# A change to a kernel

A Trainium2 kernel in Tile. Each change is traced through the code before it is run; then its result is given, and at the end why.

## The inputs

The reference program's inputs, by name, type and shape:

~~~text
x: float32 [16, 128, 256]
cond_1: float32 [16, 1]
itok_B_0_7: int32 [16]
L0_cond_Wq: float32 [256, 256]
L0_cond_Wk: float32 [256, 256]
L0_cond_Wv: float32 [256, 256]
L0_cond_Wo: float32 [256, 256]
L0_attn_W_qkv: float32 [256, 8192]
L0_attn_W_z: float32 [256, 4096]
L0_attn_W_b: float32 [256, 32]
L0_attn_W_a: float32 [256, 32]
L0_attn_conv_w: float32 [8192, 4]
L0_attn_dt_bias: float32 [32]
L0_attn_A_log: float32 [32]
L0_attn_norm_w: float32 [128]
L0_attn_W_out: float32 [4096, 256]
L0_cond2_Wg: float32 [256, 1024]
L0_cond2_Wu: float32 [256, 1024]
L0_cond2_Wd: float32 [1024, 256]
L0_cond2_Ag: float32 [8, 256, 16]
L0_cond2_Bg: float32 [8, 16, 1024]
L0_cond2_Au: float32 [8, 256, 16]
L0_cond2_Bu: float32 [8, 16, 1024]
L0_cond2_Ad: float32 [8, 1024, 16]
L0_cond2_Bd: float32 [8, 16, 256]
L0_ffn_gate_w: float32 [256, 768]
L0_ffn_up_w: float32 [256, 768]
L0_ffn_down_w: float32 [768, 256]
L0_ffn_gate_scale: float32 [768]
L0_ffn_up_scale: float32 [768]
L0_ffn_down_scale: float32 [256]
~~~

## The kernel

This version passes the check below. Parts that the changes do not touch are left out, as marked.

~~~python
from contextlib import ExitStack
import concourse.bass as bass
import concourse.tile as tile
from concourse import mybir
from concourse._compat import with_exitstack
from concourse.masks import make_causal_mask, make_identity
F32 = mybir.dt.float32
I32 = mybir.dt.int32
AF = mybir.ActivationFunctionType
ALU = mybir.AluOpType
AX = mybir.AxisListType
PSUM = bass.MemoryType.PSUM
P = 128
NB = 16
S = 128
D = 256
NT = NB * S
ND = D // P
NG = 4
GS = NB // NG
GT = GS * S
NH = 16
HD = 16
NK = 16
NV = 32
KEY = NK * P
C = 64
HALVES = (slice(0, C), slice(C, P))
NP = 2 * GS
BL = 32
BLOCKS = tuple(slice(BL * b, BL * (b + 1)) for b in range(P // BL))
NU = BL // NP
# ... lines 33 to 37 left out
def merge(*lists):
    steps = [((i + 0.5) / len(ls), n, f) for n, ls in enumerate(lists) for i, f in enumerate(ls)]
    for _, _, f in sorted(steps, key=lambda t: t[:2]):
        f()
@with_exitstack
def tile_adaln_attn_ffn(
    ctx: ExitStack,
    tc: tile.TileContext,
    x, xT, prec, itok, wqT, wkT, wvT, woT,
    w_qkv, w_z, w_b, w_a, conv_w, dt_bias, a_log, norm_w, w_out,
    wg, wu, wd, ag, bg, au, bu, ad, bd,
    gate_w, up_w, down_w, gate_s, up_s, down_s,
    out,
):
    nc = tc.nc
# ... lines 53 to 58 stand in the diff
        G.memset(t, value)
        return t
    ident = const.tile([P, P], F32, name="ident")
# ... lines 62 to 87 stand in the diff
        p1 = st.enter_context(tc.tile_pool(name="p1", bufs=2))
        ps_a = st.enter_context(tc.tile_pool(name="ps_a", bufs=2, space=PSUM))
        ps_s = st.enter_context(tc.tile_pool(name="ps_s", bufs=3, space=PSUM))
        ps_t = st.enter_context(tc.tile_pool(name="ps_t", bufs=2, space=PSUM))
        ps_o = st.enter_context(tc.tile_pool(name="ps_o", bufs=1, space=PSUM))
        xT_sb = w1.tile([P, ND, NT], F32, name="xT_sb")
        wq_sb = w1.tile([P, ND, D], F32, name="wq_sb")
        wk_sb = w1.tile([P, ND, D], F32, name="wk_sb")
        wv_sb = w1.tile([P, ND, D], F32, name="wv_sb")
# ... lines 97 to 104 stand in the diff
        nc.sync.dma_start(out=xT_sb[:, :, 0:GT], in_=xTv[:, :, 0:GT])
        nc.sync.dma_start(out=wv_sb, in_=wvT.rearrange("(c p) e -> p c e", p=P))
        nc.scalar.dma_start(out=pr, in_=prec.rearrange("b o -> (b o)").partition_broadcast(P))
        nc.sync.dma_start(out=wo_sb, in_=woT.rearrange("(c p) e -> p c e", p=P))
        for g in range(1, NG):
            nc.sync.dma_start(out=xT_sb[:, :, g * GT : (g + 1) * GT], in_=xTv[:, :, g * GT : (g + 1) * GT])
        nc.sync.dma_start(out=wba[:, :, 0:NV], in_=w_b.rearrange("(c p) h -> p c h", p=P))
        nc.sync.dma_start(out=wba[:, :, NV:], in_=w_a.rearrange("(c p) h -> p c h", p=P))
        nc.scalar.dma_start(out=dtb, in_=dt_bias.partition_broadcast(P))
        nc.scalar.dma_start(out=nega, in_=a_log.partition_broadcast(P))
        V.tensor_scalar(pr, pr, 4.0, 0.25, ALU.min, ALU.mult)
        grp = {}
        def project(g):
            d = grp[g] = {}
            qT = d["q"] = p1.tile([P, ND, GT], F32, name="qT", tag="qT")
            kT = d["k"] = p1.tile([P, ND, GT], F32, name="kT", tag="kT")
            vt = d["v"] = p1.tile([P, GS, D], F32, name="vt", tag="vt")
            d["oT"] = p1.tile([P, ND, GT], F32, name="oT", tag="oT")
            def qk(w, dst, e):
                ps = ps_a.tile([P, GT], F32, name="ps_qk", tag="a")
                for c in range(ND):
                    T.matmul(ps, lhsT=w[:, c, e * P : (e + 1) * P], rhs=xT_sb[:, c, g * GT : (g + 1) * GT],
                             start=c == 0, stop=c == ND - 1)
                A.copy(dst[:, e, :], ps)
            def vproj(i):
                ps = ps_a.tile([P, 2, D], F32, name="ps_v", tag="a")
                for j in range(2):
                    t0 = g * GT + (2 * i + j) * S
                    for c in range(ND):
                        T.matmul(ps[:, j, :], lhsT=xT_sb[:, c, t0 : t0 + S], rhs=wv_sb[:, c, :],
                                 start=c == 0, stop=c == ND - 1)
                V.tensor_copy(vt[:, 2 * i : 2 * i + 2, :], ps)
            return (
                [lambda e=e: qk(wq_sb, qT, e) for e in range(ND)]
                + [lambda e=e: qk(wk_sb, kT, e) for e in range(ND)]
                + [lambda i=i: vproj(i) for i in range(GS // 2)]
            )
        HB = P // HD
        unit = {}
        def front(b, e):
# ... lines 145 to 151 left out
            def scores(n):
# ... lines 153 to 155 left out
                V.scalar_tensor_tensor(out=d["s"][:, 4 * n : 4 * n + 4, :], in0=ps, scalar=pr[:, b : b + 1],
                                       in1=causal[:, None, :].to_broadcast([P, 4, S]),
                                       op0=ALU.mult, op1=ALU.add)
            def soft():
                s = d["s"]
                mx = p1.tile([P, HB], F32, name="mx", tag="mx")
                V.tensor_reduce(out=mx, in_=s, axis=AX.X, op=ALU.max)
                G.tensor_tensor(s, s, mx[:, :, None].to_broadcast([P, HB, S]), ALU.subtract)
                A.activation(s, s, AF.Exp)
            def total():
                sm = p1.tile([P, HB], F32, name="sm", tag="sm")
                d["r"] = p1.tile([P, HB], F32, name="rs", tag="rs")
                V.tensor_reduce(out=sm, in_=d["s"], axis=AX.X, op=ALU.add)
                V.reciprocal(d["r"], sm)
            return [expand, lambda: scores(0), lambda: scores(1), soft, total]
        def back(b, e):
            g, i = divmod(b, GS)
            d = unit[b, e]
            def turn(n):
                if n == 0:
                    d["pT"] = p1.tile([P, HB, S], F32, name="pT", tag="pT")
                    d["po"] = ps_o.tile([P, HB, HD], F32, name="ps_o", tag="o")
                ps = ps_t.tile([P, 4, S], F32, name="ps_pt", tag="t")
                for j in range(4):
                    T.transpose(ps[:, j, :], d["s"][:, 4 * n + j, :], ident)
                A.copy(d["pT"][:, 4 * n : 4 * n + 4, :], ps)
            def weigh(n):
                for j in range(4 * n, 4 * n + 4):
                    c0 = e * P + j * HD
                    T.matmul(d["po"][:, j, :], lhsT=d["pT"][:, j, :], rhs=grp[g]["v"][:, i, c0 : c0 + HD],
                             start=True, stop=True)
            def place():
                ot = p1.tile([P, HB, HD], F32, name="ot", tag="ot")
                V.tensor_tensor(ot, d["po"], d["r"][:, :, None].to_broadcast([P, HB, HD]), ALU.mult)
                d["ot"] = ot
            def turn_out():
                ps = ps_t.tile([P, P], F32, name="ps_ot", tag="t")
                T.transpose(ps, d["ot"].rearrange("p h d -> p (h d)"), ident)
                V.tensor_copy(grp[g]["oT"][:, e, i * S : (i + 1) * S], ps)
                del unit[b, e]
# ... lines 196 to 207 stand in the diff
            lists = []
            if n < len(units):
                lists.append(front(*units[n]))
            if n:
                lists.append(back(*units[n - 1]))
            g, k = divmod(n, GS * ND)
            if k == 4 and g + 1 < NG:
                lists.append(project(g + 1))
            if k == 1 and g:
# ... lines 217 to 258 stand in the diff
        G.memset(Ws[i], 0.0)
        Ts.append(c2.tile([C, NP, C], F32, name=f"T{i}", tag=f"T{i}"))
        G.memset(Ts[i], 0.0)
# ... lines 262 to 268 stand in the diff
        nc.sync.dma_start(out=w[:, :, 0, :], in_=qkv[:, :, kh * P : (kh + 1) * P])
# ... lines 270 to 295 stand in the diff
            V.scalar_tensor_tensor(out=cv[:, :, sh:], in0=psv[:, :, : S - sh],
                                   scalar=cw[:, col, 3 - sh : 4 - sh], in1=cv[:, :, sh:],
                                   op0=ALU.mult, op1=ALU.add)
        return cv
    def keys(u):
        kh, g = u
        d = un[u] = {}
        def qk(j):
            if j == 0:
                d["kq"] = pa.tile([P, GS, 2, S], F32, name="kq", tag="kq", bufs=2)
            cv = conv(g, w_qk[u], 1 - j, NK + kh if j == 0 else kh)
# ... lines 307 to 342 stand in the diff
            ps = ps_m.tile([P, 2, 2, S], F32, name="ps_kq", tag="m")
            for j in range(2):
                s = 2 * n + j
                T.matmul(ps[:, j, :, :], lhsT=d["kq"][:, s, 0, :], rhs=d["kq"][:, s, :, :],
                         start=True, stop=True)
            dec = d["aT"][:, 4 * n : 4 * n + 4, :].rearrange("p (s h) t -> p s h t", h=2)
            for j, name in enumerate(("bT", "aT")):
                V.tensor_tensor(d[name][:, 4 * n : 4 * n + 4, :].rearrange("p (s h) t -> p s h t", h=2),
                                ps[:, :, j : j + 1, :].to_broadcast([P, 2, 2, S]), dec, ALU.mult)
        def diagonal():
            if k == 0:
                batch[index[u] // NU] = {"D": pa.tile([P, BL, BL], F32, name="diag", tag="diag")}
# ... lines 355 to 361 stand in the diff
        st_ = {}
        def begin():
            Z = st_["Z"] = pa.tile([P, 4 * HB8], F32, name="lanes", tag="lanes")
            X = st_["X"] = pa.tile([P, 4 * HB8], F32, name="inv", tag="inv")
            G.memset(X, 0.0)
            G.memset(X[:, 0 : BL * (BL + 1)].rearrange("p (i j) -> p i j", j=BL + 1)[:, :, 0], 1.0)
            V.transpose(out=Z[:, 0 : BL * BL], in_=bt["D"].rearrange("p i q -> p (i q)"))
        def product(name):
            return pa.tile([P, 2048], F32, name="prod", tag="prod")
        def row(r):
            Z4 = st_["Z"].rearrange("p (s q) -> p s q", q=HB8)
            X4 = st_["X"].rearrange("p (s q) -> p s q", q=HB8)
            t = product("row")[:, 0 : 4 * r * r].rearrange("p (s c j) -> p s c j", s=4, c=r)
            V.tensor_tensor(t, Z4[:, :, r * BL : r * BL + r][:, :, None, :].to_broadcast([P, 4, r, r]),
                            X4[:, :, 0 : r * BL].rearrange("p s (j k) -> p s k j", k=BL)[:, :, 0:r, :], ALU.mult)
# ... lines 377 to 385 stand in the diff
            if not second:
                st_["G"] = pa.tile([P, 2, 8, 8], F32, name="gm", tag="gm")
            for m in range(2):
                o = 16 * m
                if second:
                    times(t[:, m], grid(st_["X"], o + 8, o + 16, o + 8, o + 16), st_["G"][:, m])
                else:
                    times(t[:, m], grid(st_["Z"], o + 8, o + 16, o, o + 8), grid(st_["X"], o, o + 8, o, o + 8))
            if second:
                for m in range(2):
                    o = 16 * m
                    V.tensor_reduce(out=grid(st_["X"], o + 8, o + 16, o, o + 8), in_=t[:, m], axis=AX.X,
                                    op=ALU.add, negate=True)
            else:
                V.tensor_reduce(out=st_["G"], in_=t, axis=AX.X, op=ALU.add)
        def merge16(second, part):
            X, Z = st_["X"], st_["Z"]
            if not second:
                if part == 0:
                    st_["G2"] = pa.tile([P, 16, 16], F32, name="gm2", tag="gm2")
# ... lines 406 to 418 stand in the diff
            bt["U"] = pc.tile([P, BL, BL], F32, name="Uc", tag="Uc", bufs=2)
            bt["T"] = pc.tile([P, BL, BL], F32, name="Tc", tag="Tc", bufs=2)
            V.transpose(out=bt["T"].rearrange("p q j -> p j q"), in_=X.rearrange("p i j -> p j i"))
            V.transpose(out=bt["U"].rearrange("p q i -> p i q"), in_=X)
        return ([begin] + [lambda r=r: row(r) for r in range(1, 8)] + [lambda: merge8(False), lambda: merge8(True)]
                + [lambda p=p: merge16(False, p) for p in range(2)] + [lambda p=p: merge16(True, p) for p in range(2)]
                + [end])
    def mergers(u):
        d = un[u]
        k = index[u] % NU
        bt = batch[index[u] // NU]
        W, Tt = Ws[index[u] % 2], Ts[index[u] % 2]
        U1, T1 = bt["U"][:, NP * k : NP * (k + 1), :], bt["T"][:, NP * k : NP * (k + 1), :]
        def place():
            d["W"] = W
            for b in BLOCKS:
                G.tensor_copy(W[b, :, b], U1[b])
            for b in BLOCKS[:2]:
                G.tensor_copy(Tt[b, :, b], T1[b])
        def lower():
            d["M"] = pc.tile([P, NP, BL], F32, name="Mi", tag="Mi")
            ps = [ps_l.tile([P, NP, BL], F32, name="ps_lo", tag="l") for _ in range(2)]
            for p in range(NP):
                for h in range(2):
                    a, b = BLOCKS[2 * h], BLOCKS[2 * h + 1]
# ... lines 444 to 450 stand in the diff
                for h in range(2):
                    a, b = BLOCKS[2 * h], BLOCKS[2 * h + 1]
                    T.matmul(ps[h][a, p, :], lhsT=d["M"][b, p, :], rhs=U1[b, p, :], start=True, stop=True)
            for h in range(2):
                a, b = BLOCKS[2 * h], BLOCKS[2 * h + 1]
                A.copy(W[a, :, b], ps[h][a])
        def grow_t():
            a, b = BLOCKS[:2]
            ps = ps_l.tile([P, NP, BL], F32, name="ps_tl", tag="l")
            for p in range(NP):
                T.matmul(ps[b, p, :], lhsT=U1[b, p, :], rhs=d["M"][b, p, :], start=True, stop=True)
            V.tensor_copy(Tt[b, :, a], ps[b])
        def last():
            lo, hi = HALVES
            d["M2"] = pc.tile([P, NP, C], F32, name="M2", tag="M2", bufs=1)
            ps = ps_l.tile([P, NP, C], F32, name="ps_lv", tag="l")
            for p in range(NP):
                T.matmul(ps[hi, p, :], lhsT=d["bT"][lo, p, hi], rhs=Tt[:, p, :], start=True, stop=True)
            A.activation(d["M2"][hi], ps[hi], AF.Copy, scale=-1.0)
        def last_u():
            lo, hi = HALVES
            ps = ps_l.tile([P, NP, C], F32, name="ps_lu", tag="l")
            for p in range(NP):
                T.matmul(ps[lo, p, :], lhsT=d["M2"][hi, p, :], rhs=W[hi, p, hi], start=True, stop=True)
            A.copy(W[lo, :, hi], ps[lo])
        return [place, lower, grow_t, grow, last, last_u]
    def values(u):
        kh, g = u
        d = un[u]
# ... lines 480 to 502 stand in the diff
            v = d["v"].rearrange("p s h t -> p (s h) t")
            ps = ps_m.tile([P, 4, S], F32, name="ps_y", tag="m")
            for j in range(4):
                p = 4 * n + j
# ... lines 507 to 542 stand in the diff
            nc.sync.dma_start(out=t, in_=src)
        low = pa.tile([P, 2, ND, P], F32, name="low_sb", tag="prod")
        for i, (name, src) in enumerate((("ag", ag), ("au", au))):
            pre[name] = low[:, i]
            nc.sync.dma_start(out=low[:, i], in_=src.rearrange("(c p) r -> p c r", p=P))
        loaded("wg0", wg[0:P], "kq", bufs=2)
        loaded("wg1", wg[P:D], "kq", bufs=2)
        loaded("bg", bg, "sqa")
        loaded("wu0", wu[0:P], "lanes")
# ... lines 552 to 569 stand in the diff
            pending = inverse((n - NU - 1) // NU)
            half = len(pending) // 2 + 1
            lists.append(pending[:half])
            pending = pending[half:]
        elif at(NU + 2) and (n - NU - 2) % NU == 0:
            lists.append(pending)
        if at(MERGE):
            lists.append(mergers(at(MERGE)))
# ... lines 578 to 584 stand in the diff
    with ExitStack() as st:
        w3 = st.enter_context(tc.tile_pool(name="w3", bufs=1))
        p3 = st.enter_context(tc.tile_pool(name="p3", bufs=2))
        ps_g = st.enter_context(tc.tile_pool(name="ps_g", bufs=4, space=PSUM))
        ps_x = st.enter_context(tc.tile_pool(name="ps_x", bufs=4, space=PSUM))
        def loaded(shape, src, name, dtype=F32):
            t = w3.tile(shape, dtype, name=name, tag=name)
            nc.sync.dma_start(out=t, in_=src)
            return t
        acc = w3.tile([P, NB, D], F32, name="acc3", tag="acc3")
        for g in range(NG):
            nc.sync.dma_start(out=acc[:, g * GS : (g + 1) * GS, :], in_=x1[g * GS : (g + 1) * GS].rearrange("b s d -> s b d"))
        tok = loaded([P, NB], itok.partition_broadcast(P), "tok", I32)
        gq = loaded([P, ND, QI], gate_w.rearrange("(c p) f -> p c f", p=P), "gq")
        uq = loaded([P, ND, QI], up_w.rearrange("(c p) f -> p c f", p=P), "uq")
        dq = loaded([P, NQI, D], down_w.rearrange("(c p) e -> p c e", p=P), "dq")
        ad_sb = loaded([P, NFI, P], ad.rearrange("(c p) r -> p c r", p=P), "ad_sb")
        wd_sb = loaded([P, NFI, D], wd.rearrange("(c p) e -> p c e", p=P), "wd_sb")
        bd_sb = loaded([P, D], bd, "bd_sb")
        gsc = loaded([P, NQI], gate_s.rearrange("(c p) -> p c", p=P), "gsc")
        usc = loaded([P, NQI], up_s.rearrange("(c p) -> p c", p=P), "usc")
        dsc = loaded([P, D], down_s.partition_broadcast(P), "dsc")
        tokf = w3.tile([P, NB], F32, name="tokf")
        V.tensor_copy(tokf, tok)
        row = w3.tile([P, 1], I32, name="row")
        G.iota(row, pattern=[[0, 1]], base=0, channel_multiplier=1)
# ... lines 611 to 614 left out
        def quantize(t, n):
            m = w3.tile([P, QI * ND], F32, name="qm", tag="qm")[:, :n]
            V.tensor_scalar(m.bitcast(I32), t.bitcast(I32), 0x7F800000, None, ALU.bitwise_and)
            V.tensor_scalar(m, m, 2.0**-6, 1.5 * 2.0**20, ALU.max, ALU.mult)
            V.tensor_tensor(t, t, m, ALU.add)
            V.tensor_tensor(t, t, m, ALU.subtract)
            G.tensor_tensor(m, t, t, ALU.mult)
            G.tensor_scalar(m, m, 448.0 * 448.0, 3e38, ALU.is_gt, ALU.mult)
# ... lines 623 to 631 left out
        def adapted(g):
            d = grp3[g] = {}
            def turn(c):
                if c == 0:
                    d["x"] = p3.tile([P, ND, GT], F32, name="x1T", tag="x1T")
                    d["h"] = p3.tile([P, NFI, GT], F32, name="hid", tag="hid", bufs=1)
                ps = ps_x.tile([P, GS, S], F32, name="ps_xt", tag="x")
                for s in range(GS):
                    T.transpose(ps[:, s, :], acc[:, g * GS + s, c * P : (c + 1) * P], ident)
                A.copy(d["x"][:, c, :], ps.rearrange("p s t -> p (s t)"))
# ... lines 642 to 654 left out
            def hidden(i):
                pg = one_of("wg", pre["bg"], "lg", i)
                gs = p3.tile([P, GT], F32, name="gs", tag="gs")
# ... lines 658 to 679 left out
        def quantized(g):
            d = grp3[g]
            def fuse(i):
# ... lines 683 to 688 left out
                gs = p3.tile([P, GT], F32, name="gs", tag="gs")
# ... lines 690 to 695 left out
            def down(n):
                ps = ps_x.tile([P, 2, D], F32, name="ps_qd", tag="x")
                for j in range(2):
                    t0 = (2 * n + j) * S
# ... lines 700 to 708 left out
        for g in range(NG + 1):
            lists = []
# ... lines 711 to 718 left out
def _layouts(i):
# ... lines 720 to 722 left out
    rows = lambda a: c(np.asarray(a).reshape(-1, a.shape[2]))
# ... lines 724 to 758 left out
def kernel(**inputs):
# ... lines 760 to 763 left out
    for name, a in _layouts(inputs).items():
        arrays[f"in_{name}_dram"] = a
        args.append(nc.dram_tensor(f"in_{name}_dram", a.shape, mybir.dt.from_np(a.dtype), kind="ExternalInput").ap())
    args.append(nc.dram_tensor("out_0_dram", (NB, S, D), F32, kind="ExternalOutput").ap())
# ... lines 768 to 771 left out
~~~

## The check

Each version is built for the chip and then run in the instruction-level simulator with its race detector on. The run must end, and the outputs must be finite and agree with the reference within bounds. A version can fail by a data race, a semaphore race, a deadlock, NaN or inf, wrong values, a read of memory that it has not written, or a refusal by the build. The simulator fills memory that was never written with NaN and refuses most reads of bytes that still belong to an earlier tile. Tile gives a tile its slot at its first write; tiles of one tag take their slots in the order in which the code first writes them, while other ready work may be reordered; a deadlock over slots is found when the kernel is built.

## Change 1, to the kernel above

~~~diff
--- before.py
+++ after.py
@@ -53,6 +53,7 @@
     V, A, G, T = nc.vector, nc.scalar, nc.gpsimd, nc.tensor
     const = ctx.enter_context(tc.tile_pool(name="const", bufs=1))
     keep = ctx.enter_context(tc.tile_pool(name="keep", bufs=1))
+    pa = ctx.enter_context(tc.tile_pool(name="pa", bufs=1))
     dram = ctx.enter_context(tc.tile_pool(name="dram", bufs=1, space=bass.MemoryType.DRAM))
     def filled(shape, value, name):
         t = const.tile(shape, F32, name=name, tag=name)
@@ -62,26 +63,31 @@
     make_identity(nc, ident)
     causal = const.tile([P, P], F32, name="causal")
     make_causal_mask(nc, causal, mask_val=-1e30)
-    tri_gt = filled([P, P], 1.0, "tri_gt")
-    G.affine_select(out=tri_gt, in_=tri_gt, pattern=[[-1, P]], compare_op=ALU.is_gt,
-                    fill=0.0, base=0, channel_multiplier=1)
-    tri_le = filled([P, P], 1.0, "tri_le")
-    G.affine_select(out=tri_le, in_=tri_le, pattern=[[1, P]], compare_op=ALU.is_ge,
+    tri = filled([P, P], 1.0, "tri")
+    G.affine_select(out=tri, in_=tri, pattern=[[1, P]], compare_op=ALU.is_ge,
                     fill=0.0, base=0, channel_multiplier=-1)
-    ones_1 = filled([P, P], 1.0, "ones_1")
-    ones_n = filled([P, P], float(P), "ones_n")
-    ones_m = filled([P, P], 1.0 / P, "ones_m")
-    eps_1 = filled([P, 1], 1e-6, "eps_1")
-    eps_n = filled([P, 1], 1e-6 * P, "eps_n")
+    G.memset(tri[HALVES[0], HALVES[1]], 0.0)
+    tri_2 = const.tile([P, P], F32, name="tri_2")
+    G.tensor_copy(tri_2, tri)
+    G.memset(tri_2[HALVES[0], HALVES[0]], -1.0)
+    G.affine_select(out=tri_2[HALVES[0], HALVES[0]], in_=tri_2[HALVES[0], HALVES[0]], pattern=[[-1, C]],
+                    compare_op=ALU.is_gt, fill=0.0, base=0, channel_multiplier=1)
+    ones = filled([P, BL], 1.0, "ones")
     one = filled([P, 1], 1.0, "one")
+    root = filled([P, GS], 0.5, "root")
+    inv_root = filled([P, NP], -0.5, "inv_root")
     headmask = filled([P, P // HD], 1.0, "headmask")
     G.affine_select(out=headmask, in_=headmask, pattern=[[-HD, P // HD]], compare_op=ALU.is_ge,
                     fill=0.0, base=0, channel_multiplier=1)
     G.affine_select(out=headmask, in_=headmask, pattern=[[HD, P // HD]], compare_op=ALU.is_ge,
                     fill=0.0, base=HD - 1, channel_multiplier=-1)
-    hT = keep.tile([P, ND, NT], F32, name="hT")
     beta = keep.tile([P, NK, NB, 2], F32, name="beta")
-    gdec = keep.tile([P, NK, NB, 2], F32, name="gdec")
+    off = keep.tile([P, NK, NB, 2, 2], F32, name="off")
+    dtb = keep.tile([P, NV], F32, name="dtb")
+    nega = keep.tile([P, NV], F32, name="nega")
+    hTs = {}
+    h_dram = dram.tile([NG, P, ND, GT], F32, name="h_dram")
+    sums = dram.tile([NK * NB * 2, S], F32, name="sums")
     onehot = keep.tile([P, NB], F32, name="onehot")
     with ExitStack() as st:
         w1 = st.enter_context(tc.tile_pool(name="w1", bufs=1))
@@ -97,8 +103,6 @@
         wo_sb = w1.tile([P, ND, D], F32, name="wo_sb")
         wba = w1.tile([P, ND, 2 * NV], F32, name="wba")
         pr = w1.tile([P, NB], F32, name="pr")
-        dtb = w1.tile([P, NV], F32, name="dtb")
-        nega = w1.tile([P, NV], F32, name="nega")
         xTv = xT.rearrange("(c p) t -> p c t", p=P)
         for w, t in ((wqT, wq_sb), (wkT, wk_sb)):
             nc.sync.dma_start(out=t, in_=w.rearrange("(c p) e -> p c e", p=P))
@@ -196,12 +200,26 @@
             return [lambda: turn(0), lambda: turn(1), lambda: weigh(0), lambda: weigh(1), place, turn_out]
         def output(g):
             def step(e):
+                if e == 0:
+                    hTs[g] = keep.tile([P, ND, GT], F32, name="hT", tag="hT", bufs=2) if g < 2 else \
+                        p1.tile([P, ND, GT], F32, name="hT_out", tag="hT_out")
                 ps = ps_a.tile([P, GT], F32, name="ps_h", tag="a")
                 for c in range(ND):
                     T.matmul(ps, lhsT=wo_sb[:, c, e * P : (e + 1) * P], rhs=grp[g]["oT"][:, c, :],
                              start=c == 0, stop=c == ND - 1)
-                V.tensor_copy(hT[:, e, g * GT : (g + 1) * GT], ps)
-            return [lambda e=e: step(e) for e in range(ND)]
+                V.tensor_copy(hTs[g][:, e, :], ps)
+            def gates():
+                ps = ps_a.tile([P, GS, 2 * NV], F32, name="ps_ba", tag="a")
+                for j in range(GS):
+                    for c in range(ND):
+                        T.matmul(ps[:, j, :], lhsT=hTs[g][:, c, j * S : (j + 1) * S], rhs=wba[:, c, :],
+                                 start=c == 0, stop=c == ND - 1)
+                A.copy(ba[:, g * GS : (g + 1) * GS, :], ps)
+                if g > 1:
+                    nc.sync.dma_start(out=h_dram[g], in_=hTs[g])
+            return [lambda e=e: step(e) for e in range(ND)] + [gates]
+        gate_in = pa.tile([P, 2048], F32, name="gate_in", tag="prod")
+        ba = gate_in[:, 0:1024].rearrange("p (b h) -> p b h", b=NB)
         merge(project(0))
         units = [(b, e) for b in range(NB) for e in range(ND)]
         for n in range(len(units) + 1):
@@ -217,42 +235,20 @@
                 lists.append(output(g - 1))
             merge(*lists)
         merge(output(NG - 1))
-        ba = w1.tile([P, NB, 2 * NV], F32, name="ba")
-        for hb in range(2):
-            ps = ps_a.tile([P, NB // 2, 2 * NV], F32, name="ps_ba", tag="a")
-            for j in range(NB // 2):
-                t0 = (hb * NB // 2 + j) * S
-                for c in range(ND):
-                    T.matmul(ps[:, j, :], lhsT=hT[:, c, t0 : t0 + S], rhs=wba[:, c, :],
-                             start=c == 0, stop=c == ND - 1)
-            A.copy(ba[:, hb * NB // 2 : (hb + 1) * NB // 2, :], ps)
-        A.activation(beta.rearrange("p k b h -> p b k h"),
-                     ba[:, :, 0:NV].rearrange("p b (k h) -> p b k h", h=2), AF.Sigmoid)
-        a = w1.tile([P, NB, NV], F32, name="a")
-        ea = w1.tile([P, NB, NV], F32, name="ea")
-        V.tensor_tensor(a, ba[:, :, NV:], dtb[:, None, :].to_broadcast([P, NB, NV]), ALU.add)
-        A.activation(ea, a, AF.Abs)
-        A.activation(ea, ea, AF.Exp, scale=-1.0)
-        A.activation(ea, ea, AF.Ln, bias=one)
-        V.scalar_tensor_tensor(out=a, in0=a, scalar=0.0, in1=ea, op0=ALU.max, op1=ALU.add)
-        A.activation(nega, nega, AF.Exp)
-        V.tensor_scalar(nega, nega, -1.0, None, ALU.mult)
-        V.tensor_tensor(gdec.rearrange("p k b h -> p b k h"), a.rearrange("p b (k h) -> p b k h", h=2),
-                        nega.rearrange("p (k h) -> p k h", h=2)[:, None, :, :].to_broadcast([P, NB, NK, 2]),
-                        ALU.mult)
     x1 = dram.tile([NB, S, D], F32, name="x1")
-    pa = ctx.enter_context(tc.tile_pool(name="pa", bufs=1))
     st = ExitStack()
     c2 = st.enter_context(tc.tile_pool(name="c2", bufs=1))
     w2 = st.enter_context(tc.tile_pool(name="w2", bufs=2))
     pc = st.enter_context(tc.tile_pool(name="pc", bufs=1))
     ps_p = st.enter_context(tc.tile_pool(name="ps_p", bufs=2, space=PSUM))
-    ps_l = st.enter_context(tc.tile_pool(name="ps_l", bufs=4, space=PSUM))
+    ps_l = st.enter_context(tc.tile_pool(name="ps_l", bufs=2, space=PSUM))
     ps_m = st.enter_context(tc.tile_pool(name="ps_m", bufs=2, space=PSUM))
+    ps_r = st.enter_context(tc.tile_pool(name="ps_r", bufs=1, space=PSUM))
     cw = c2.tile([P, 2 * NK + NV, 4], F32, name="cw")
     nc.sync.dma_start(out=cw, in_=conv_w)
     nw = c2.tile([P, 1], F32, name="nw")
     nc.sync.dma_start(out=nw, in_=norm_w.rearrange("(p o) -> p o", o=1))
+    V.tensor_scalar(nw, nw, (P * 1e-6) ** -0.5, None, ALU.mult)
     Ws, Ts = [], []
     for i in range(2):
         Ws.append(c2.tile([P, NP, P], F32, name=f"W{i}", tag=f"W{i}"))
@@ -262,7 +258,7 @@
     units = [(kh, g) for g in range(NG) for kh in range(NK)]
     index = {u: n for n, u in enumerate(units)}
     qkv = w_qkv.rearrange("(c p) f -> p c f", p=P)
-    w_qk, w_vz, accs, un, batch = {}, {}, {}, {}, {}
+    w_qk, w_vz, w_o, x_in, sum_of, un, batch = {}, {}, {}, {}, {}, {}, {}
     def load_qk(u):
         kh, g = u
         w = w_qk[u] = w2.tile([P, ND, 2, P], F32, name="w_qk", tag="wqk")
@@ -270,26 +266,79 @@
         nc.sync.dma_start(out=w[:, :, 1, :], in_=qkv[:, :, KEY + kh * P : KEY + (kh + 1) * P])
     def load_vz(u):
         kh, g = u
-        w = w2.tile([P, ND, 4, P], F32, name="w_vz", tag="wvz")
-        wo = w2.tile([P, 2, D], F32, name="wo_head", tag="wo")
+        w = w_vz[u] = w2.tile([P, ND, 4, P], F32, name="w_vz", tag="wvz")
         nc.sync.dma_start(out=w[:, :, 0:2, :].rearrange("p c h f -> p c (h f)"),
                           in_=qkv[:, :, 2 * KEY + kh * 2 * P : 2 * KEY + (kh + 1) * 2 * P])
         nc.sync.dma_start(out=w[:, :, 2:4, :].rearrange("p c h f -> p c (h f)"),
                           in_=w_z.rearrange("(c p) f -> p c f", p=P)[:, :, kh * 2 * P : (kh + 1) * 2 * P])
+    def load_o(u):
+        kh, g = u
+        wo = w_o[u] = w2.tile([P, 2, D], F32, name="wo_head", tag="wo")
         nc.sync.dma_start(out=wo, in_=w_out[kh * 2 * P : (kh + 1) * 2 * P, :].rearrange("(h p) e -> p h e", p=P))
-        w_vz[u] = (w, wo)
         if kh == 0:
-            accs[g] = pc.tile([P, GS, D], F32, name="acc", tag="acc", bufs=2)
-            nc.sync.dma_start(out=accs[g], in_=x[g * GS : (g + 1) * GS].rearrange("b s d -> s b d"))
+            x_in[g] = pc.tile([P, GS, D], F32, name="x_in", tag="x_in")
+            nc.sync.dma_start(out=x_in[g], in_=x[g * GS : (g + 1) * GS].rearrange("b s d -> s b d"))
+    def load_h(g):
+        hTs[g] = keep.tile([P, ND, GT], F32, name="hT", tag="hT", bufs=2)
+        nc.sync.dma_start(out=hTs[g], in_=h_dram[g])
+    def gates():
+        a = gate_in[:, 1024:1536]
+        ea = gate_in[:, 1536:2048]
+        a3 = a.rearrange("p (b h) -> p b h", b=NB)
+        gd = gate_in[:, 0:512]
+        def logs():
+            A.activation(beta.rearrange("p k b h -> p b k h"),
+                         ba[:, :, 0:NV].rearrange("p b (k h) -> p b k h", h=2), AF.Sigmoid)
+            V.tensor_tensor(a3, ba[:, :, NV:], dtb[:, None, :].to_broadcast([P, NB, NV]), ALU.add)
+            A.activation(ea, a, AF.Abs)
+            A.activation(ea, ea, AF.Exp, scale=-1.0)
+            A.activation(nega, nega, AF.Exp)
+            A.activation(ea, ea, AF.Ln, bias=one)
+            V.scalar_tensor_tensor(out=a, in0=a, scalar=0.0, in1=ea, op0=ALU.max, op1=ALU.add)
+            V.tensor_scalar(nega, nega, -1.0, None, ALU.mult)
+            V.tensor_tensor(gd.rearrange("p (k b h) -> p b k h", b=NB, h=2), a3.rearrange("p b (k h) -> p b k h", h=2),
+                            nega.rearrange("p (k h) -> p k h", h=2)[:, None, :, :].to_broadcast([P, NB, NK, 2]),
+                            ALU.mult)
+        def rows():
+            ps = ps_m.tile([P, 4, S], F32, name="ps_rows", tag="m")
+            for j in range(4):
+                T.matmul(ps[:, j, :], lhsT=gd[:, j * P : (j + 1) * P], rhs=tri, start=True, stop=True)
+            V.tensor_copy(a.rearrange("p (j t) -> p j t", j=4), ps)
+            nc.sync.dma_start(out=sums.rearrange("(j p) t -> p j t", p=P), in_=a.rearrange("p (j t) -> p j t", j=4))
+        def offsets():
+            for i, w in enumerate((tri, tri_2)):
+                ps = ps_m.tile([P, NK * NB * 2], F32, name="ps_off", tag="m")
+                T.matmul(ps, lhsT=w, rhs=gd, start=True, stop=True)
+                V.tensor_copy(off.rearrange("p k b h i -> p (k b h) i")[:, :, i], ps)
+        return [logs, rows, offsets]
+    def load_sums(n):
+        t = sum_of[n] = pc.tile([P, 2, NP, S], F32, name="aT", tag="aT", bufs=5)
+        for i in range(2):
+            kh, g = units[n + i]
+            r0 = (kh * NB + g * GS) * 2
+            nc.sync.dma_start(out=t[:, i].rearrange("p q t -> p (q t)"),
+                              in_=sums[r0 : r0 + NP].rearrange("q t -> (q t)").partition_broadcast(P))
+    def fades(n):
+        t = sum_of[n]
+        def log(i):
+            kh, g = units[n + i]
+            o = off[:, kh, g * GS : (g + 1) * GS].rearrange("p s h i -> p (s h) i")
+            t4 = t[:, i].rearrange("p q (i c) -> p q i c", i=2)
+            G.tensor_tensor(t4, t4, o[:, :, :, None].to_broadcast([P, NP, 2, C]), ALU.subtract)
+            G.affine_select(out=t[:, i], in_=t[:, i], pattern=[[0, NP], [1, S]], compare_op=ALU.is_ge,
+                            fill=-1e30, base=0, channel_multiplier=-1)
+        def exp():
+            A.activation(t, t, AF.Exp)
+        return [lambda: log(0), lambda: log(1), exp]
     def mm_in(g, w, blk):
         ps = ps_p.tile([P, GT], F32, name="ps_in", tag="p")
         for c in range(ND):
-            T.matmul(ps, lhsT=w[:, c, blk, :], rhs=hT[:, c, g * GT : (g + 1) * GT],
+            T.matmul(ps, lhsT=w[:, c, blk, :], rhs=hTs[g][:, c, :],
                      start=c == 0, stop=c == ND - 1)
         return ps
     def conv(g, w, blk, col):
         ps = mm_in(g, w, blk)
-        cv = pc.tile([P, GS, S], F32, name="cv", tag="cv", bufs=3)
+        cv = pc.tile([P, GS, S], F32, name="cv", tag="cv", bufs=4)
         psv = ps.rearrange("p (s t) -> p s t", t=S)
         A.activation(cv, psv, AF.Copy, scale=cw[:, col, 3:4])
         for sh in (1, 2, 3):
@@ -307,36 +356,31 @@
             A.activation(d["kq"][:, :, j, :], cv, AF.Silu)
         def square():
             d["sqa"] = pa.tile([P, GS, 2, S], F32, name="sqa", tag="sqa")
-            G.tensor_tensor(d["sqa"], d["kq"], d["kq"], ALU.mult)
-        def norm(j):
-            ps = ps_p.tile([P, GS, S], F32, name="ps_ss", tag="p")
-            T.matmul(ps, lhsT=ones_n if j else ones_1, rhs=d["sqa"][:, :, j, :], start=True, stop=True)
-            A.activation(d["sqa"][:, :, j, :], ps, AF.Ln, bias=eps_n if j else eps_1)
-        def scale():
-            A.activation(d["sqa"], d["sqa"], AF.Exp, scale=-0.5)
-            G.tensor_tensor(d["kq"], d["kq"], d["sqa"], ALU.mult)
-        return [lambda: qk(0), lambda: qk(1), square, lambda: norm(0), lambda: norm(1), scale]
+            A.activation(d["sqa"], d["kq"], AF.Square)
+        def norms():
+            ps = ps_l.tile([P, 2 * GS, BL], F32, name="ps_n", tag="l")
+            for b in BLOCKS:
+                T.matmul(ps[b], lhsT=ones, rhs=d["sqa"][:, :, :, b], start=True, stop=True)
+            tr = pc.tile([P, 2 * GS, BL], F32, name="turned", tag="turned")
+            V.transpose(out=tr.rearrange("p s t -> p (s t)"), in_=ps.rearrange("p s t -> p (s t)"))
+            nn = d["nn"] = pc.tile([P, 2, GS], F32, name="nn", tag="nn", bufs=10)
+            V.tensor_scalar(nn, tr[:, :, 0].rearrange("p (s j) -> p j s", j=2), 1e-6, None, ALU.add)
+            rc = pc.tile([P, GS], F32, name="rc", tag="rc", bufs=2)
+            V.reciprocal(rc, nn[:, 0, :])
+            d["c"] = pc.tile([P, GS, 2], F32, name="c", tag="c", bufs=2)
+            V.tensor_tensor(d["c"], beta[:, kh, g * GS : (g + 1) * GS, :],
+                            rc[:, :, None].to_broadcast([P, GS, 2]), ALU.mult)
+            d["kn"] = pc.tile([P, GS], F32, name="kn", tag="kn", bufs=9)
+            G.tensor_tensor(d["kn"], nn[:, 0, :], root, ALU.pow)
+        return [lambda: qk(0), lambda: qk(1), square, norms]
     def decays(u):
         kh, g = u
         d = un[u]
-        gs = slice(g * GS, (g + 1) * GS)
         k = index[u] % NU
-        def spread():
-            at = d["aT"] = pc.tile([P, NP, S], F32, name="aT", tag="aT", bufs=9)
-            G.tensor_tensor(at, tri_le[:, None, :].to_broadcast([P, NP, S]),
-                            gdec[:, kh, gs, :].rearrange("p s h -> p (s h)")[:, :, None].to_broadcast([P, NP, S]),
-                            ALU.mult)
-        def decay(n):
-            ps = ps_m.tile([P, 4, S], F32, name="ps_dec", tag="m")
-            half = d["aT"][:, 4 * n : 4 * n + 4, :]
-            T.matmul(ps, lhsT=tri_gt, rhs=half, start=True, stop=True)
-            A.activation(half, ps, AF.Exp)
         def weight():
-            dec = d["aT"]
-            G.affine_select(out=dec, in_=dec, pattern=[[0, NP], [1, S]], compare_op=ALU.is_ge,
-                            fill=0.0, base=0, channel_multiplier=-1)
-            G.tensor_tensor(dec, dec,
-                            beta[:, kh, gs, :].rearrange("p s h -> p (s h)")[:, :, None].to_broadcast([P, NP, S]),
+            n = index[u]
+            dec = d["aT"] = sum_of[n - n % 2][:, n % 2]
+            G.tensor_tensor(dec, dec, d["c"].rearrange("p s h -> p (s h)")[:, :, None].to_broadcast([P, NP, S]),
                             ALU.mult)
             d["bT"] = pc.tile([P, NP, S], F32, name="bT", tag="bT", bufs=7)
         def products(n):
@@ -355,7 +399,7 @@
             D_ = batch[index[u] // NU]["D"]
             for b in BLOCKS:
                 G.tensor_copy(D_[b, :, NP * k : NP * (k + 1)], d["bT"][b, :, b].rearrange("p q i -> p i q"))
-        return [spread, lambda: decay(0), lambda: decay(1), weight, lambda: products(0), lambda: products(1), diagonal]
+        return [weight, lambda: products(0), lambda: products(1), diagonal]
     def inverse(n):
         bt = batch[n]
         HB8 = BL * 8 + 8
@@ -377,9 +421,9 @@
             V.tensor_reduce(out=X4[:, :, r * BL : r * BL + r], in_=t, axis=AX.X, op=ALU.add, negate=True)
         def grid(t, i0, i1, j0, j1):
             return t[:, 0 : BL * BL].rearrange("p (i j) -> p i j", j=BL)[:, i0:i1, j0:j1]
-        def times(out_tile, lhs, rhs):
+        def times(out_tile, lhs, rhs, engine=V):
             r, j, c = lhs.shape[1], lhs.shape[2], rhs.shape[2]
-            V.tensor_tensor(out_tile, lhs[:, :, None, :].to_broadcast([P, r, c, j]),
+            engine.tensor_tensor(out_tile, lhs[:, :, None, :].to_broadcast([P, r, c, j]),
                             rhs.rearrange("p j c -> p c j")[:, None, :, :].to_broadcast([P, r, c, j]), ALU.mult)
         def merge8(second):
             t = product("m8")[:, 0:1024].rearrange("p (m r c j) -> p m r c j", m=2, r=8, c=8)
@@ -406,13 +450,13 @@
                 j0 = 8 * part
                 nj = 16 - j0
                 t = product("m")[:, 0 : 128 * nj].rearrange("p (r c j) -> p r c j", r=16, c=8)
-                times(t, grid(Z, 16, 32, j0, 16), grid(X, j0, 16, 8 * part, 8 * part + 8))
+                times(t, grid(Z, 16, 32, j0, 16), grid(X, j0, 16, 8 * part, 8 * part + 8), G)
                 V.tensor_reduce(out=st_["G2"][:, :, 8 * part : 8 * part + 8], in_=t, axis=AX.X, op=ALU.add)
             else:
                 nj = 8 * (part + 1)
                 r0 = 16 + 8 * part
                 t = product("m")[:, 0 : 128 * nj].rearrange("p (r c j) -> p r c j", r=8, c=16)
-                times(t, grid(X, r0, r0 + 8, 16, 16 + nj), st_["G2"][:, 0:nj, :])
+                times(t, grid(X, r0, r0 + 8, 16, 16 + nj), st_["G2"][:, 0:nj, :], G)
                 V.tensor_reduce(out=grid(X, r0, r0 + 8, 0, 16), in_=t, axis=AX.X, op=ALU.add, negate=True)
         def end():
             X = st_["X"][:, 0 : BL * BL].rearrange("p (i j) -> p i j", j=BL)
@@ -444,7 +488,7 @@
                     T.matmul(ps[h][b, p, :], lhsT=d["bT"][a, p, b], rhs=T1[a, p, :], start=True, stop=True)
             for h in range(2):
                 b = BLOCKS[2 * h + 1]
-                V.tensor_scalar(d["M"][b], ps[h][b], -1.0, None, ALU.mult)
+                A.activation(d["M"][b], ps[h][b], AF.Copy, scale=-1.0)
         def grow():
             ps = [ps_l.tile([P, NP, BL], F32, name="ps_up", tag="l") for _ in range(2)]
             for p in range(NP):
@@ -480,23 +524,31 @@
         def val(h):
             if h == 0:
                 d["v"] = pc.tile([P, GS, 2, S], F32, name="v", tag="v", bufs=2)
-            cv = d["vT", h] = conv(g, w_vz[u][0], h, 2 * NK + 2 * kh + h)
+            cv = d["vT", h] = conv(g, w_vz[u], h, 2 * NK + 2 * kh + h)
             A.activation(cv, cv, AF.Silu)
-        def val_turn(h):
-            ps = ps_p.tile([P, GS, S], F32, name="ps_vt", tag="p")
-            for s in range(GS):
-                T.transpose(ps[:, s, :], d["vT", h][:, s, :], ident)
-            A.copy(d["v"][:, :, h, :], ps)
+        def val_turn(n):
+            ps = ps_p.tile([P, 2, 2, S], F32, name="ps_vt", tag="p")
+            for j in range(2):
+                for h in range(2):
+                    T.transpose(ps[:, j, h, :], d["vT", h][:, 2 * n + j, :], ident)
+            for j in range(2):
+                s = 2 * n + j
+                A.activation(d["v"][:, s, :, :], ps[:, j, :, :], AF.Copy, scale=d["kn"][:, s : s + 1])
         return [lambda: val(0), lambda: val(1), lambda: val_turn(0), lambda: val_turn(1)]
     def outputs(u):
         kh, g = u
         d = un[u]
-        def gate(h):
-            if h == 0:
+        def gate(n):
+            if n == 0:
                 d["z"] = pc.tile([P, NP, S], F32, name="z", tag="z", bufs=2)
-            ps = mm_in(g, w_vz[u][0], 2 + h)
-            A.activation(d["z"].rearrange("p (s h) t -> p s h t", h=2)[:, :, h, :],
-                         ps.rearrange("p (s t) -> p s t", t=S), AF.Silu)
+            ps = ps_p.tile([P, 2, 2 * S], F32, name="ps_z", tag="p")
+            for j in range(2):
+                t0 = (2 * n + j) * S
+                for c in range(ND):
+                    T.matmul(ps[:, j, :], lhsT=hTs[g][:, c, t0 : t0 + S], rhs=w_vz[u][:, c, 2:4, :].rearrange("p h f -> p (h f)"),
+                             start=c == 0, stop=c == ND - 1)
+            A.activation(d["z"][:, 4 * n : 4 * n + 4, :].rearrange("p q f -> p (q f)"),
+                         ps.rearrange("p s f -> p (s f)"), AF.Silu)
         def new_values(n):
             if n == 0:
                 d["y"] = pc.tile([P, NP, S], F32, name="y", tag="y")
@@ -507,36 +559,52 @@
                 T.matmul(ps[:, j, :], lhsT=d["W"][:, p, :], rhs=v[:, p, :], start=True, stop=True)
             A.copy(d["y"][:, 4 * n : 4 * n + 4, :], ps)
         def attend(n):
-            ps = d["po", n] = ps_m.tile([P, 4, S], F32, name="ps_ot", tag="m")
+            ps = ps_m.tile([P, 4, S], F32, name="ps_ot", tag="m")
             for j in range(4):
                 p = 4 * n + j
-                T.matmul(ps[:, j, :], lhsT=d["y"][:, p, :], rhs=d["aT"][:, p, :], start=True, stop=True)
-            d["sq"] = pc.tile([P, 4, S], F32, name="sq", tag="sq")
-            A.activation(d["sq"], ps, AF.Square)
-        def mean(n):
-            ps = ps_m.tile([P, 4, S], F32, name="ps_ms", tag="m")
-            T.matmul(ps, lhsT=ones_m, rhs=d["sq"], start=True, stop=True)
-            r = pc.tile([P, 4, S], F32, name="r", tag="r")
-            A.activation(r, ps, AF.Ln, bias=eps_1)
-            A.activation(r, r, AF.Exp, scale=-0.5)
+                T.matmul(ps[:, j, :], lhsT=d["aT"][:, p, :], rhs=d["y"][:, p, :], start=True, stop=True)
+            sq = pc.tile([P, 4, S], F32, name="sq", tag="sq")
+            A.activation(sq, ps, AF.Square)
             z = d["z"][:, 4 * n : 4 * n + 4, :]
-            G.tensor_tensor(z, r, z, ALU.mult)
-            V.scalar_tensor_tensor(out=z, in0=d["po", n], scalar=nw, in1=z, op0=ALU.mult, op1=ALU.mult)
+            V.tensor_tensor(z, ps, z, ALU.mult)
+            if n == 0:
+                d["r"] = pc.tile([P, NP], F32, name="r", tag="r", bufs=2)
+            r = d["r"][:, 4 * n : 4 * n + 4]
+            V.tensor_reduce(out=r, in_=sq, axis=AX.X, op=ALU.add)
+            V.scalar_tensor_tensor(out=r.rearrange("p (s h) -> p s h", h=2), in0=r.rearrange("p (s h) -> p s h", h=2),
+                                   scalar=1.0 / (P * P * 1e-6),
+                                   in1=d["nn"][:, 1, 2 * n : 2 * n + 2][:, :, None].to_broadcast([P, 2, 2]),
+                                   op0=ALU.mult, op1=ALU.add)
+        def norm():
+            G.tensor_tensor(d["r"], d["r"], inv_root, ALU.pow)
+            G.tensor_tensor(d["z"], d["z"], d["r"][:, :, None].to_broadcast([P, NP, S]), ALU.mult)
+        return [lambda: new_values(0), lambda: new_values(1), lambda: gate(0), lambda: gate(1),
+                lambda: attend(0), lambda: attend(1), norm]
+    def finish_unit(u):
+        kh, g = u
+        d = un[u]
+        def turn(n):
+            ps = ps_m.tile([P, 4, S], F32, name="ps_zt", tag="m")
+            for j in range(4):
+                T.transpose(ps[:, j, :], d["z"][:, 4 * n + j, :], ident)
+            d["zT", n] = pc.tile([P, 4, S], F32, name="zT", tag="zT", bufs=2)
+            A.activation(d["zT", n], ps, AF.Copy, scale=nw)
         def project(n):
-            ps = ps_m.tile([P, 2, D], F32, name="ps_out", tag="m")
+            if kh == 0 and n == 0:
+                x_in[g, "ps"] = ps_r.tile([P, GS, D], F32, name="ps_out", tag="r")
+            ps = x_in[g, "ps"]
             for j in range(2):
                 for h in range(2):
-                    T.matmul(ps[:, j, :], lhsT=d["z"][:, 4 * n + 2 * j + h, :], rhs=w_vz[u][1][:, h, :],
-                             start=h == 0, stop=h == 1)
-            part = accs[g][:, 2 * n : 2 * n + 2, :]
-            V.tensor_tensor(part, ps, part, ALU.add)
+                    T.matmul(ps[:, 2 * n + j, :], lhsT=d["zT", n][:, 2 * j + h, :], rhs=w_o[u][:, h, :],
+                             start=kh == j == h == 0, stop=kh == NK - 1 and j == h == 1)
+            if kh == NK - 1:
+                part = x_in[g][:, 2 * n : 2 * n + 2, :]
+                V.tensor_tensor(part, ps[:, 2 * n : 2 * n + 2, :], part, ALU.add)
             if n == 1:
                 del un[u]
                 if kh == NK - 1:
-                    nc.sync.dma_start(out=x1[g * GS : (g + 1) * GS].rearrange("b s d -> s b d"), in_=accs[g])
-        return [lambda: new_values(0), lambda: new_values(1), lambda: gate(0), lambda: gate(1),
-                lambda: attend(0), lambda: mean(0), lambda: attend(1), lambda: mean(1),
-                lambda: project(0), lambda: project(1)]
+                    nc.sync.dma_start(out=x1[g * GS : (g + 1) * GS].rearrange("b s d -> s b d"), in_=x_in[g])
+        return [lambda: turn(0), lambda: turn(1), lambda: project(0), lambda: project(1)]
     def ffn_loads():
         def loaded(name, src, tag, **kw):
             t = pre[name] = pa.tile([P, FI], F32, name=name, tag=tag, **kw)
@@ -552,18 +620,26 @@
         loaded("wu1", wu[P:D], "inv")
         loaded("bu", bu, "diag")
     pre = {}
-    MERGE, OUT = 7, 8
+    MERGE, OUT, LAST = 7, 8, 9
     N = len(units)
     load_qk(units[0])
-    for n in range(N + OUT):
+    for n in range(N + LAST):
         at = lambda lag: units[n - lag] if 0 <= n - lag < N else None
         lists = []
+        if n == 0:
+            lists.append(gates() + [lambda: load_sums(0)] + [lambda i=i: fades(0)[i]() for i in range(3)])
         if n + 1 < N:
             load_qk(units[n + 1])
         if at(MERGE - 1):
             load_vz(at(MERGE - 1))
+        if at(OUT):
+            load_o(at(OUT))
+        if n % NK == LAST and 1 <= n // NK < NG - 1:
+            load_h(n // NK + 1)
         if at(0):
             lists.append(keys(at(0)))
+        if n % 2 == 0 and 0 < n < N:
+            lists.append(fades(n))
         if at(1):
             lists.append(decays(at(1)))
         if at(NU + 1) and (n - NU - 1) % NU == 0:
@@ -578,7 +654,11 @@
             lists.append(values(at(MERGE)))
         if at(OUT):
             lists.append(outputs(at(OUT)))
+        if at(LAST):
+            lists.append(finish_unit(at(LAST)))
         merge(*lists)
+        if n % 2 and n + 1 < N:
+            load_sums(n + 1)
         if n == N + 2:
             ffn_loads()
     st.close()
~~~

### Trace

1. The diff in order.
   - `pa` opens early.
   - Constants become `tri`, `tri_2`, `ones`, `root`, `inv_root`.
   - `hT` becomes `hTs` (keep tag "hT", 2 slots, or `hT_out`), with `h_dram` and `sums` in DRAM. `off` replaces `gdec`; `dtb` and `nega` move to `keep`.
   - `output` gains a `gates` step into `gate_in` (tag "prod").
   - `ps_l` drops 4 to 2 and `ps_r` is new; `nw` is rescaled.
   - Loads are split into `load_o`, `load_h`, `load_sums`.
   - `gates` and `fades` replace the decay matmuls.
   - `norms` replaces norm/scale; `c`, `kn`, `nn` carry the scales.
   - `times` gets G; `lower` moves a copy to A.
   - `val_turn`, `gate`, `attend`, `norm` are rewritten. `finish_unit` accumulates in PSUM at lag 9.

2. PSUM banks. `ps_out` is [P,4,256] F32, 4096 bytes, 2 banks. The sum is `ps_p` 2 + `ps_l` 2 + `ps_m` 2 + `ps_r` 2 = 8, exactly the space. Phase 1 keeps 2+3+2+1 = 8.

3. Can two slots of tag "l" cycle? `lower` and `grow` each hold two tiles and read them in the same step; `norms` and the others hold one and read it in the same step. No tile of the tag waits on a later one, so the order of first writes drains.

4. Decay algebra. `tri[l,t]` is 1 for t>=l, with rows 0-63 by columns 64-127 cleared, so `sums` restarts at t=64. `off` 0 is the same restarted sum at i; `off` 1 from `tri_2` gives minus the sum over i<l<64 for low i, and the local sum for high i. For t<64: cs[t]-cs[i]. For t>=64 and low i: local[t] plus the rest of the first half. Both equal the old sum over i<l<=t. Entries with t<i become -1e30 before Exp, hence 0.

5. `gate_in` overlap. `ba` is columns 0:1024, `gd` 0:512, `a` 1024:1536, `ea` 1536:2048. `gd` is written after both reads of `ba` in `logs`. `rows` overwrites `a` only after `gd` used it. All lie in one tile, so Tile orders them. All 16 batches of `ba` are filled, four per `output(g)`, the last by `merge(output(NG - 1))`. The tag's next tenant, "prod" of `inverse(0)`, comes at n=5.

6. `sums` rows. Row j*128+p takes `ps[p,j,:]`, column (k b h) of `gd`; `r0 = (kh*NB + g*GS)*2` and 8 rows match that. At n=0 the seven-step list has `logs` at 0.07, `rows` 0.21, `offsets` 0.36, `load_sums(0)` 0.5; `norms` of unit 0 is at 0.875, so `beta` is written first. `fades(0)` is called lazily after `sum_of[0]` exists. The DRAM write and read pass through one Tile-tracked tile.

7. Slots of "aT", 5 pairs. Pair n is last read by `attend` of unit n+1 at iteration n+9. Pair 10 is loaded after the merge of iteration 9, where unit 1's `attend` runs. Exactly five suffice.

8. Other tags.
   - `nn`: 10 for lag 0..8.
   - `kn`: 9 for 0..7.
   - `c`: 2 for 0..1.
   - `z`: 2 for 8..9.
   - `wo`: 2 for 8..9.
   - `cv`: 4; an iteration writes qk0, val0, qk1, val1, and `val_turn(1)` frees the last of them.
   - `wvz` is loaded at lag 6 and used to lag 8 with two slots; the load merely waits for a `gate` that does not depend on it.

9. `hTs`. g0 is last read by unit 15's `gate` at n=23; `load_h(2)` comes at n=25 and is first used at n=32. `load_h(3)` at n=41 follows g1's last read at n=39 and precedes n=48. Groups 2 and 3 reach `h_dram` in phase 1.

10. Does `x_in`, one slot, deadlock? `load_o` for unit 16 runs at the top of n=24, before unit 15's `finish_unit` there. The load of `x_in[1]` needs the slot freed by the add and the store to `x1`, on the same sync queue. The store depends on `w_o` of unit 15, loaded at n=23, and on `ps_out`, not on the waiting load. Tile gives the slot at first write and lets other ready work go ahead, so the store is not held behind it. No cycle.

11. PSUM accumulation over 16 heads. `start=kh == j == h == 0` is true only for kh=0, j=0, h=0, once for each n. Slices 2n and 2n+1 are one 2 KiB bank. That start clears the bank's bits; j=1 then finds them clear and overwrites; later heads add. No other tile shares the bank, so no foreign `first_mm` touches it. This is the PSUM page's first idiom in the Trainium skill, with disjoint columns. The next group's tile is first written at n=25, after the adds of n=24.

12. `norms`. Four matmuls put [32,256] at partitions 0/32/64/96, in separate column tiles with K=128; the Trainium skill allows different column tiles in one bank. `ps` is fully written. The 32x32 transpose turns `ps[32b+t,q,p]` into `tr[32b+p,q,t]`, so column 0 is the squared norm of each token. Output [32,8,32] against rhs [128,4,2,32] has 256 elements on both sides, with s and j mergeable.

13. Scaling. With raw k, `c`=beta/n_i makes bT' = bT·|k_t|/|k_i|, a similarity, so the inverse is scaled alike. v is scaled by `kn`=|k|, so y' = |k|y, and aT' y' leaves only q's norm. `r` = sum/(P·P·1e-6)+n_q; times P·1e-6 that is mean + 1e-6·P·n_q, the old denominator times P·n_q. `nw` carries (P·1e-6)^-0.5. Values agree.

14. Layouts. `attend` gives [t,f]; `gate` gives z as [t, 2j+h, f]; `r` is per token; `turn` gives [f,t], where `nw` per partition is right. `zT` slice 2j+h meets `w_o[:, h, :]`. No layout slip.

15. Engines. G touches only SBUF: `times` and both pows (`root` [P,4], `inv_root` [P,8], positive bases). The Trainium skill does not say whether GpSimd has pow; nothing printed refuses it. `attend` has one PSUM input per V instruction. A and V on one bank are serialised by Tile.

16. Space in phase 2. "aT" +4 KiB, `cv` +2, `zT` +4, `turned` +1; `acc`→`x_in` -4, `r` -2, keep about -6, constants about -1. Growth is nil. Phase 1 holds `pa` early (about 35 KiB) but sheds `hT` and the a/ea tiles.

17. Weighing. No certain fault was found. The riskiest access is the long accumulation in `ps_out`, closed by the single start per bank; next comes the `x_in` slot wait, closed by the independence of the store. Remaining doubt sits on GpSimd pow and the matmul's differing ranks. The forecast is a pass.

Verdict before the run: it passes the check (chance of passing: 77 in 100).

### Result

The version passed the check. It also gave the right result on a Trainium2 chip.

## Why change 1 passed

A near version was refused by the build:

~~~text
AssertionError: tensor_scalar on nc.gpsimd: op0=pow and op1=bypass must each be one of bypass, add, subtract, mult, max, min, is_equal, is_gt, is_ge, is_le, is_lt, the Pool engine's TENSOR_SCALAR op set (neuron-cc: NCC_IXCG966 "Instruction engine check failed (Pool)"; a bit-vector op pair is a Vector-engine-only form there, NCC_IBIR766). not_equal and the bit-vector ops run on nc.vector.tensor_scalar; divide, pow, mod and abs_max on neither engine's tensor_scalar
  line 846, in kernel: tile_adaln_attn_ffn(tc, *args)
  line 656, in tile_adaln_attn_ffn: merge(*lists)
  line 41, in merge: f()
  line 371, in norms: G.tensor_scalar(d["kn"], nn[:, 0, :], 0.5, None, ALU.pow)
~~~

From that version to this one:

~~~diff
--- before.py
+++ after.py
@@ -75,4 +75,6 @@
     ones = filled([P, BL], 1.0, "ones")
     one = filled([P, 1], 1.0, "one")
+    root = filled([P, GS], 0.5, "root")
+    inv_root = filled([P, NP], -0.5, "inv_root")
     headmask = filled([P, P // HD], 1.0, "headmask")
     G.affine_select(out=headmask, in_=headmask, pattern=[[-HD, P // HD]], compare_op=ALU.is_ge,
@@ -247,4 +249,5 @@
     nw = c2.tile([P, 1], F32, name="nw")
     nc.sync.dma_start(out=nw, in_=norm_w.rearrange("(p o) -> p o", o=1))
+    V.tensor_scalar(nw, nw, (P * 1e-6) ** -0.5, None, ALU.mult)
     Ws, Ts = [], []
     for i in range(2):
@@ -369,5 +372,5 @@
                             rc[:, :, None].to_broadcast([P, GS, 2]), ALU.mult)
             d["kn"] = pc.tile([P, GS], F32, name="kn", tag="kn", bufs=9)
-            G.tensor_scalar(d["kn"], nn[:, 0, :], 0.5, None, ALU.pow)
+            G.tensor_tensor(d["kn"], nn[:, 0, :], root, ALU.pow)
         return [lambda: qk(0), lambda: qk(1), square, norms]
     def decays(u):
@@ -522,5 +525,5 @@
             if h == 0:
                 d["v"] = pc.tile([P, GS, 2, S], F32, name="v", tag="v", bufs=2)
-            cv = d["vT", h] = conv(g, w_vz[u][0], h, 2 * NK + 2 * kh + h)
+            cv = d["vT", h] = conv(g, w_vz[u], h, 2 * NK + 2 * kh + h)
             A.activation(cv, cv, AF.Silu)
         def val_turn(n):
@@ -574,5 +577,5 @@
                                    op0=ALU.mult, op1=ALU.add)
         def norm():
-            G.tensor_scalar(d["r"], d["r"], P * 1e-6, -0.5, ALU.mult, ALU.pow)
+            G.tensor_tensor(d["r"], d["r"], inv_root, ALU.pow)
             G.tensor_tensor(d["z"], d["z"], d["r"][:, :, None].to_broadcast([P, NP, S]), ALU.mult)
         return [lambda: new_values(0), lambda: new_values(1), lambda: gate(0), lambda: gate(1),
@@ -594,5 +597,5 @@
                 for h in range(2):
                     T.matmul(ps[:, 2 * n + j, :], lhsT=d["zT", n][:, 2 * j + h, :], rhs=w_o[u][:, h, :],
-                             start=kh == 0 and h == 0, stop=kh == NK - 1 and h == 1)
+                             start=kh == j == h == 0, stop=kh == NK - 1 and j == h == 1)
             if kh == NK - 1:
                 part = x_in[g][:, 2 * n : 2 * n + 2, :]
~~~

The printed run shows one thing: the near version stopped in the build at `G.tensor_scalar(d["kn"], nn[:, 0, :], 0.5, None, ALU.pow)`, because pow is not in the Pool engine's TENSOR_SCALAR set. That rule comes from the message. The passing version writes `G.tensor_tensor(d["kn"], nn[:, 0, :], root, ALU.pow)` with `root` filled with 0.5, and `inv_root` with -0.5 for `d["r"]`. The factor `P * 1e-6`, once in the `norm` call, moves into `nw` as `(P * 1e-6) ** -0.5`, so the value is the same.

Another place that could easily break is `ps_out`, held over 16 heads. Slices 2n and 2n+1 fill one 2 KiB bank, and a `first_mm` clears the bits of the whole bank (PSUM page). `start=kh == j == h == 0` fires once per bank, so j=1 overwrites clear bits and later heads add. The near version's `start=kh == 0 and h == 0` would fire again at j=1 and clear the finished bits of slice 2n; head 1 would then overwrite head 0 there. Not run: the build stopped first.

Slots also close: "aT" keeps exactly five pairs live, and the store of `x_in` does not depend on the load that waits for its slot.

The trace in hindsight. The forecast was right. Step 11 settles the start flag of `ps_out`, and step 15 raises the doubt, pow on GpSimd, on which the near version stopped, without naming the rule. One part of step 16 is false: phase 1 "sheds `hT`". The old `hT` took 16 KiB; the new `keep` slots take 2 x 4 KiB and `hT_out` another 2 x 4 KiB, 16 KiB again. What phase 1 sheds is `ba` (4 KiB), `a` and `ea` (2 KiB each), besides about 1 KiB of constants. Its `pa` total recounts to 33.75 KiB against "about 35 KiB". Step 15's doubt is settled for this build: `tensor_tensor` pow on GpSimd is accepted, `tensor_scalar` pow is not. The differing matmul ranks of `norms` also pass.

To carry over. When an op moves to GpSimd, check it against the op set of that exact instruction form: pow is refused in `tensor_scalar` but accepted in `tensor_tensor`. When PSUM accumulation groups in several slices of one bank and quadrant are open at once, as in `ps_out`, check that the start flag fires only on the first matmul in that bank and quadrant.
